# A change to a kernel

A Trainium2 kernel in raw Bass. Each change is traced through the code before it is run; then its result is given, and at the end why.

## The kernel

This version passes the check below. Parts that the changes do not touch are left out, as marked.

~~~python
from contextlib import ExitStack
import concourse.bass as bass
from concourse import mybir
F32 = mybir.dt.float32
BF16 = mybir.dt.bfloat16
I32 = mybir.dt.int32
U32 = mybir.dt.uint32
ALU = mybir.AluOpType
ACT = mybir.ActivationFunctionType
AX_X = mybir.AxisListType.X
P = 128
LN_EPS = 1e-5
# ... lines 13 to 15 left out
TOPK_FLOOR = 1e-9
TOPK = 2
RSQRT_SEED = float(0x5F3759DF)
ROW = 132
ROW_PLACE = 128
def tower_kernel(nc, x, emb, pos, g1, b1, conv_w, conv_b, g2, b2, Wq, Wk, Wv, Wr, br, W1, fb1, W2, fb2, out):
    SEQS, L = x.shape
    ROWS_EMB, D = emb.shape
    TAPS = conv_w.shape[0]
    EXPERTS, _, HID = W1.shape
    assert L == P and D == P and HID == 2 * P
    T = SEQS * L
    GS = 4
    GROUPS = SEQS // GS
    N = GS * L
    PAD = TAPS - 1
# ... lines 32 to 34 left out
    FULL = TOPK * T // P
# ... lines 36 to 40 left out
    parts = nc.dram_tensor("parts", [TOPK * T, D], F32).ap()
    with ExitStack() as ctx:
        def sb(name, shape, dt=F32):
            return ctx.enter_context(nc.sbuf_tensor(name, shape, dt))
        def sem(name):
            return ctx.enter_context(nc.semaphore(name))
        bank = [ctx.enter_context(nc.psum_tensor(f"bank{i}", [P, 512], F32)) for i in range(8)]
        ids_i = sb("ids_i", [SEQS, L], I32)
        ids_f = sb("ids_f", [SEQS, 4, L])
        ids_b = sb("ids_b", [SEQS, L], BF16)
        emb_sb = sb("emb_sb", [ROWS_EMB, D])
        pos_sb = sb("pos_sb", [P, D])
        rows4 = sb("rows4", [4, P])
        cols4 = sb("cols4", [P, 4])
        convw_sb = sb("convw_sb", [P, TAPS, 2 * D])
        wqkv = sb("wqkv", [P, 3, D])
        wqkvT = sb("wqkvT", [P, 3, D])
# ... lines 58 to 64 stand in the diff
        fb2_bc = sb("fb2_bc", [P, EXPERTS, D])
        ident = sb("ident", [P, P])
        ident_b = sb("ident_b", [P, P], BF16)
# ... lines 68 to 75 left out
        onehot = sb("onehot", [ROWS_EMB, GROUPS, N])
        work_a = sb("work_a", [P, GROUPS, N])
        work_b = sb("work_b", [P, GROUPS, N])
        work_c = sb("work_c", [P, GROUPS, N])
        work_d = sb("work_d", [P, GROUPS, N])
        x1T = sb("x1T", [P, GROUPS, GS, PAD + L])
        h0 = sb("h0", [P, GROUPS, N])
        h1 = sb("h1", [P, GROUPS, N])
# ... lines 84 to 86 left out
        routed = sb("routed", [P, GROUPS, N], BF16)
        stage = sb("stage", [P, TOPK, GROUPS, GS, ROW])
        LNS = 4
# ... lines 90 to 108 stand in the diff
        zeros_e = sb("zeros_e", [P, EXPERTS])
        tiles_upto = sb("tiles_upto", [P, EXPERTS])
        skip_rows = sb("skip_rows", [P, EXPERTS])
# ... lines 112 to 114 left out
        tile_w = sb("tile_w", [P, FULL], I32)
        tile_skip = sb("tile_skip", [P, FULL])
        tile_row_f = sb("tile_row_f", [P, FULL])
        tile_row = sb("tile_row", [P, FULL], I32)
        tail_row = sb("tail_row", [P, EXPERTS], I32)
# ... lines 120 to 124 left out
        y_sb = work_a[:].rearrange("p g (s d) -> p (g s) d", d=D)
        ids_in, emb_in, rows_in, conv_in, qkv_in = map(sem, ("ids_in", "emb_in", "rows_in", "conv_in", "qkv_in"))
        gb2_in, router_in, w1_in, w2_in, fb_in = map(sem, ("gb2_in", "router_in", "w1_in", "w2_in", "fb_in"))
        consts_ready = sem("consts_ready")
        pool_chain, dve_chain = sem("pool_chain"), sem("dve_chain")
# ... lines 130 to 145 stand in the diff
        xt_in = [sem(f"xt_in{i}") for i in range(U)]
        placed = [sem(f"placed{i}") for i in range(U)]
        t_xT_psum, t_xT, t_h_psum, t_h, t_act, t_actT_psum, t_actT, t_y_psum, t_y = map(
            sem, ("t_xT_psum", "t_xT", "t_h_psum", "t_h", "t_act", "t_actT_psum", "t_actT", "t_y_psum", "t_y"))
        parts_in = [sem(f"parts_in{g}") for g in range(GROUPS)]
        base_ready, y_out, stored = sem("base_ready"), sem("y_out"), sem("stored")
        def blocks(ap, s):
# ... lines 153 to 167 stand in the diff
            for step in range(TILES + max(TILE_STEPS.values())):
                for name, run in program.items():
                    if 0 <= step - TILE_STEPS[name] < TILES:
                        run(step - TILE_STEPS[name])
        def experts_of(eng):
            of = {}
            def load_expert(j):
                if j < FULL:
                    e = eng.value_load(tile_w[0:1, j:j + 1], min_val=0, max_val=EXPERTS - 1)
                    of[j] = bass.ds(e, 1)
                else:
                    of[j] = slice(j - FULL, j - FULL + 1)
# ... lines 180 to 187 stand in the diff
        block = ctx.enter_context(nc.Block())
        @block.sync
        def _(sp):
            sp.dma_start(ids_i[:], x).then_inc(ids_in, 16)
            sp.dma_start(emb_sb[:], emb).then_inc(emb_in, 16)
            sp.dma_start(pos_sb[:], pos).then_inc(emb_in, 16)
            for i, row in enumerate((g1, b1, conv_b[0:D], conv_b[D:2 * D])):
                sp.dma_start(rows4[i:i + 1, :], row.rearrange("(o n) -> o n", o=1)).then_inc(rows_in, 16)
            sp.dma_start(convw_sb[:], conv_w.rearrange("w i o -> i w o")).then_inc(conv_in, 16)
            for i, w in enumerate((Wq, Wk, Wv)):
                sp.dma_start(wqkv[:, i, :], w).then_inc(qkv_in, 16)
# ... lines 199 to 205 stand in the diff
                         fb1.rearrange("e h -> (e h)").partition_broadcast(P)).then_inc(fb_in, 16)
            sp.dma_start(fb2_bc[:].rearrange("p e d -> p (e d)"),
                         fb2.rearrange("e d -> (e d)").partition_broadcast(P)).then_inc(fb_in, 16)
            sp.wait_ge(consts_ready, 1)
            sp.dma_start(slots[DUMMY:DUMMY + P, :], zero_rows[:]).then_inc(dummy_out, 16)
            sp.wait_ge(count_ready, 1)
            for e in range(EXPERTS // 2):
                zero_fill(sp, e)
            sp.wait_ge(table_ready, 1)
            sp.wait_ge(dummy_out, 16)
            sp.wait_ge(rows_out, 16 * TOPK * SEQS)
            for j in range(TILES):
                u = j % U
                if j < FULL:
                    row = sp.value_load(tile_row[0:1, j:j + 1], min_val=0, max_val=DUMMY)
                else:
                    row = sp.value_load(tail_row[0:1, j - FULL:j - FULL + 1], min_val=0, max_val=DUMMY - P)
                if j == FULL:
                    sp.wait_ge(zeros_out, 16 * EXPERTS)
                if j >= U:
                    sp.wait_ge(placed[u], 16 * (j // U))
                sp.dma_start(xt[:, u, :], slots[bass.ds(row, P), :]).then_inc(xt_in[u], 16)
            for u in range(U):
                sp.wait_ge(placed[u], 16 * (TILES // U))
            both = parts.rearrange("(k b p) d -> k p b d", k=TOPK, p=P)
            for g in range(GROUPS):
                for k, buf in enumerate((work_a, work_b)):
                    sp.dma_start(by_seq(buf[:, g, :]), both[k, :, g * GS:(g + 1) * GS, :]).then_inc(parts_in[g], 16)
            tokens = out.rearrange("b t d -> t b d")
            for g in range(GROUPS):
                sp.wait_ge(y_out, g + 1)
                sp.dma_start(tokens[:, g * GS:(g + 1) * GS, :], by_seq(work_c[:, g, :])).then_inc(stored, 16)
            sp.wait_ge(stored, 16 * GROUPS)
        @block.gpsimd
        def _(pool):
            done = [0]
            def link(ins):
                done[0] += 1
                ins.then_inc(pool_chain, 1)
# ... lines 245 to 250 stand in the diff
            pool.memset(stage[:, :, :, :, D:], 0.0)
            pool.memset(chosen_sum[:, 0, :], 0.0)
            link(pool.memset(x1T[:], 0.0))
            link(pool.affine_select(out=ident[:], in_=ident[:], compare_op=ALU.not_equal, fill=1.0, base=0,
# ... lines 255 to 265 left out
                      allow_small_or_imprecise_dtypes=True)
            for k in range(TOPK):
                pool.iota(stage[:, k, :, :, ROW_PLACE:ROW_PLACE + 1].bitcast(I32), pattern=[[N, GROUPS], [P, GS], [0, 1]],
# ... lines 269 to 284 stand in the diff
            def scatter_rows(g):
                pool.wait_ge(staged, g + 1)
                pool.wait_ge(slots_ready, g + 1)
                for s in range(GS):
                    for k in range(TOPK):
                        pool.indirect_dma_start(
# ... lines 291 to 297 stand in the diff
                pool.wait_ge(t_y, j + 1)
                pool.indirect_dma_start(
                    out=parts, out_offset=bass.IndirectOffsetOnAxis(ap=xt[:, u, ROW_PLACE:ROW_PLACE + 1].bitcast(U32), axis=0),
# ... lines 301 to 303 left out
        def _(act):
            act.wait_ge(cols_psum, 1)
            act.activation(cols4[:, 0:2], bank[7][:, 0:2], ACT.Copy)
            act.activation(cols4[:, 2:4], bank[7][:, 2:4], ACT.Copy, scale=0.5).then_inc(cols_ready, 1)
            act.wait_ge(qkvT_psum, 1)
            act.activation(wqkvT[:].rearrange("p w n -> p (w n)"), bank[6][:, 0:3 * D], ACT.Copy).then_inc(qkvT_ready, 1)
            act.wait_ge(cols_ready, 1)
            def normalise(g, which, src, dst):
                act.wait_ge(ln_ready[which], g + 1)
                for s in range(GS):
                    last = act.activation(dst[s], src[s], ACT.Identity, scale=rs_work[:, which, g, 8, s:s + 1],
                                          bias=rs_work[:, which, g, 9, s:s + 1])
                last.then_inc(normed[which], 1)
# ... lines 317 to 323 stand in the diff
                               bias=cols4[:, 1:2]).then_inc(x1T_ready, 1)
            def gate(g):
                act.wait_ge(convg_psum, g + 1)
                act.activation(work["tanh"][:, g, :], bank[2][:], ACT.Tanh, scale=0.5,
                               bias=cols4[:, 3:4]).then_inc(tanh_ready, 1)
# ... lines 329 to 351 stand in the diff
            def evacuate_x(j):
                b = j % 2
                act.wait_ge(t_xT_psum, j + 1)
                act.activation(xtT[:, b, :], bank[b][:, 0:P], ACT.Copy).then_inc(t_xT, 1)
# ... lines 356 to 359 left out
            def evacuate_act(j):
                b = j % 2
                act.wait_ge(t_actT_psum, j + 1)
                act.activation(act_hT[:, b, :], bank[4 + b][:, 0:HID], ACT.Copy).then_inc(t_actT, 1)
            experts(evacuate_x=evacuate_x, evacuate_act=evacuate_act, gelu=gelu)
        @block.vector
        def _(dve):
            done = [0]
            def link(ins):
                done[0] += 1
                ins.then_inc(dve_chain, 1)
                dve.wait_ge(dve_chain, done[0])
            dve.wait_ge(ids_in, 16)
            link(dve.tensor_scalar(ids_f[:, 0, :], ids_i[:], 0.0, float(ROWS_EMB), ALU.is_lt, ALU.mult))
            link(dve.tensor_tensor(ids_f[:, 1, :], ids_f[:, 0, :], ids_i[:], ALU.add))
            dve.tensor_scalar(ids_b[:], ids_f[:, 1, :], 0.0, float(ROWS_EMB - 1), ALU.max,
                              ALU.min).then_inc(ids_ready, 1)
            dve.wait_ge(consts_ready, 1)
            for g in range(GROUPS):
# ... lines 379 to 429 stand in the diff
                dve.tensor_scalar(spike_k[:, g, :], bank[5][:], K_THRESH, None, ALU.is_ge)
                dve.tensor_scalar(spike_v[:, g, :], bank[6][:], V_THRESH, None, ALU.is_ge).then_inc(spikes_ready, 1)
            def route_mask(g):
                dve.wait_ge(score_psum, g + 1)
# ... lines 434 to 499 stand in the diff
            link(dve.tensor_scalar(tiles_i[:], count_i[:], P.bit_length() - 1, None, ALU.logical_shift_right))
            link(dve.tensor_copy(tiles_f[:], tiles_i[:]))
            dve.tensor_scalar(skip_rows[:], tiles_f[:], -float(P), float(REGION), ALU.mult, ALU.add)
            dve.scalar_tensor_tensor(out=tail_row[:], in0=tiles_f[:], scalar=float(P), in1=region_at[:], op0=ALU.mult,
                                     op1=ALU.add)
            link(dve.tensor_tensor_scan(tiles_upto[:], tiles_f[:], zeros_e[:], 0.0, ALU.add, ALU.add))
            every = [P, FULL, EXPERTS]
            link(dve.tensor_tensor(done_before[:], tile_id[:].unsqueeze(2).broadcast_to(every),
                                   tiles_upto[:].unsqueeze(1).broadcast_to(every), ALU.is_ge))
            dve.tensor_tensor(skipped[:], done_before[:], skip_rows[:].unsqueeze(1).broadcast_to(every), ALU.mult)
            link(dve.tensor_reduce(tile_expert[:], done_before[:], AX_X, ALU.add))
            link(dve.tensor_reduce(tile_skip[:], skipped[:], AX_X, ALU.add))
            dve.tensor_scalar(tile_w[:], tile_expert[:], float(EXPERTS - 1), None, ALU.min)
# ... lines 513 to 521 stand in the diff
            def add_b1(j):
                b = j % 2
                dve.wait_ge(t_h_psum, j + 1)
                dve.tensor_tensor(hid[:, b, :], bank[2 + b][:, 0:HID], flat(fb1_bc[:, expert_of(j), :]),
                                  ALU.add).then_inc(t_h, 1)
            def add_b2(j):
                u, b = j % U, j % 2
                dve.wait_ge(t_y_psum, j + 1)
                dve.tensor_tensor(y_sb[:, u, :], bank[6 + b][:, 0:D], flat(fb2_bc[:, expert_of(j), :]),
                                  ALU.add).then_inc(t_y, 1)
            experts(load_expert=load_expert, add_b2=add_b2, add_b1=add_b1)
            for g in range(GROUPS):
# ... lines 534 to 545 stand in the diff
        def _(pe):
            pe.wait_ge(consts_ready, 1)
            pe.wait_ge(ids_ready, 1)
            for g in range(GROUPS):
                for s in range(GS):
                    b = g * GS + s
                    last = pe.matmul(blocks(bank[2 + g][0:ROWS_EMB, :], s),
                                     ident_b[0:SEQS, b:b + 1].broadcast_to([SEQS, ROWS_EMB]), ids_b[:],
                                     start=True, stop=True)
                last.then_inc(ids_spread, 1)
            pe.wait_ge(rows_in, 64)
            pe.transpose(bank[7][:, 0:4], rows4[:], ident[0:4, 0:4]).then_inc(cols_psum, 1)
            pe.wait_ge(qkv_in, 48)
            pe.wait_ge(onehot_ready, GROUPS)
            for i in range(3):
                last = pe.transpose(bank[6][:, i * D:(i + 1) * D], wqkv[:, i, :], ident[:])
            last.then_inc(qkvT_psum, 1)
            def turn(dst, src):
                for s in range(GS):
                    last = pe.transpose(blocks(dst, s), src[s], ident[:])
                return last
            def parts_of(buf, g):
                return [blocks(buf[:, g, :], s) for s in range(GS)]
            def lookup(g):
                if g == 0:
                    pe.wait_ge(emb_in, 32)
# ... lines 572 to 579 stand in the diff
                turn(bank[0], parts_of(work["xhat"], g)).then_inc(xhatT_psum, 1)
            def conv(g):
                if g == 0:
                    pe.wait_ge(conv_in, 16)
                pe.wait_ge(x1T_ready, g + 1)
                for half, acc, free, full in ((1, bank[2], tanh_ready, convg_psum), (0, bank[3], a_ready, conva_psum)):
                    if g >= 1:
                        pe.wait_ge(free, g)
                    for w in range(TAPS):
# ... lines 589 to 599 stand in the diff
            def project(g):
                if g == 0:
# ... lines 602 to 608 stand in the diff
                pe.matmul(bank[5][:], wqkvT[:, 1, :], xaT, start=True, stop=True)
                for s in range(GS):
                    last = pe.matmul(blocks(bank[6], s), blocks(xaT, s), wqkvT[:, 2, :], start=True, stop=True)
                last.then_inc(qkv_psum, 1)
            def score(g):
                pe.wait_ge(spikes_ready, g + 1)
                for s in range(GS):
# ... lines 616 to 626 stand in the diff
                turn(bank[6], [stage[:, 0, g, s, 0:D] for s in range(GS)]).then_inc(xfT_psum, 1)
            def router(g):
                if g == 0:
                    pe.wait_ge(router_in, 32)
# ... lines 631 to 642 stand in the diff
                    behind = GS - 1 - s
                    pe.matmul(ranks[:, (s + 1) * EXPERTS:].rearrange("p (s e) -> p s e", e=EXPERTS), ones_b[:],
                              chosen_b[:, g, s * EXPERTS:(s + 1) * EXPERTS].unsqueeze(1)
                              .broadcast_to([P, behind, EXPERTS]), start=False, stop=False)
                pe.matmul(ranks.rearrange("p (s e) -> p s e", e=EXPERTS), ones_b[:],
                          chosen_sum[:, g, :].unsqueeze(1).broadcast_to([P, GS, EXPERTS]),
                          start=False, stop=True).then_inc(rank_psum, 1)
                if g == GROUPS - 1:
# ... lines 651 to 658 stand in the diff
            load_expert, expert_of = experts_of(pe)
            def turn_x(j):
                u, b = j % U, j % 2
                pe.wait_ge(xt_in[u], 16 * (j // U + 1))
                pe.transpose(bank[b][:, 0:P], xt[:, u, 0:D], ident[:]).then_inc(t_xT_psum, 1)
# ... lines 664 to 668 left out
            def turn_act(j):
                b = j % 2
                pe.wait_ge(t_act, j + 1)
                for c in range(2):
                    last = pe.transpose(bank[4 + b][:, c * P:(c + 1) * P], act_h[:, b, c * P:(c + 1) * P], ident[:])
                last.then_inc(t_actT_psum, 1)
            def second(j):
# ... lines 676 to 679 left out
                for c in range(2):
                    last = pe.matmul(bank[6 + b][:, 0:D], act_hT[:, b, c * P:(c + 1) * P],
                                     flat(w2_sb[:, expert_of(j), c, :]), start=(c == 0), stop=(c == 1))
                last.then_inc(t_y_psum, 1)
# ... lines 684 to 702 left out
~~~

## The check

Each version is built for the chip and then run in the instruction-level simulator with its race detector on. The run must end, and the outputs must be finite and agree with the reference within bounds. A version can fail by a data race, a semaphore race, a deadlock, NaN or inf, wrong values, a read of memory that it has not written, or a refusal by the build. The simulator fills memory that was never written with NaN and refuses most reads of bytes that still belong to an earlier tile.

## Change 1, to the kernel above

~~~diff
--- before.py
+++ after.py
@@ -58,7 +58,8 @@
         g2_bc = sb("g2_bc", [P, D])
         b2_bc = sb("b2_bc", [P, D])
         wr_sb = sb("wr_sb", [P, EXPERTS])
-        br_bc = sb("br_bc", [P, EXPERTS])
+        br_row = sb("br_row", [1, EXPERTS])
+        ones_row = sb("ones_row", [1, P])
         w1_sb = sb("w1_sb", [P, EXPERTS, HID])
         w2_sb = sb("w2_sb", [P, EXPERTS, 2, D])
         fb1_bc = sb("fb1_bc", [P, EXPERTS, HID])
@@ -90,19 +91,24 @@
         stats = sb("stats", [P, LNS, GROUPS, GS, 6])
         mean_var = sb("mean_var", [P, LNS, GROUPS, GS, 2])
         rs_work = sb("rs_work", [P, LNS, GROUPS, 10, GS])
-        probs = sb("probs", [P, GROUPS, 4, GS * EXPERTS])
-        row_stat = sb("row_stat", [P, GROUPS, 4, GS])
-        top8 = sb("top8", [P, GROUPS, GS, 8])
-        top8_at = sb("top8_at", [P, GROUPS, GS, 8], U32)
-        top_at = sb("top_at", [P, GROUPS, GS, TOPK])
+        logits = sb("logits", [P, GROUPS * GS, EXPERTS])
+        top8 = sb("top8", [P, GROUPS * GS, 8])
+        top8_at = sb("top8_at", [P, GROUPS * GS, 8], U32)
         chosen = sb("chosen", [P, GROUPS, TOPK, GS * EXPERTS])
         chosen_b = sb("chosen_b", [P, GROUPS, GS * EXPERTS], BF16)
+        group_sum = sb("group_sum", [P, GROUPS, EXPERTS])
         chosen_sum = sb("chosen_sum", [P, GROUPS + 1, EXPERTS], BF16)
-        rank_at = sb("rank_at", [P, GROUPS, 3, GS * EXPERTS])
+        rank_at = sb("rank_at", [P, GROUPS, GS * EXPERTS])
+        rank_of = sb("rank_of", [P, GROUPS, TOPK, GS * EXPERTS])
+        slot_f = sb("slot_f", [P, GROUPS, TOPK * GS])
         slot_of = sb("slot_of", [P, GROUPS, TOPK, GS], I32)
-        slot_f = sb("slot_f", [P, GROUPS, TOPK * GS])
-        w_work = sb("w_work", [P, GROUPS, 3, GS])
-        w_top = sb("w_top", [P, GROUPS, TOPK, GS])
+        shifted = sb("shifted", [P, GROUPS * GS, EXPERTS])
+        exps = sb("exps", [P, GROUPS * GS, EXPERTS])
+        top_shifted = sb("top_shifted", [P, GROUPS * GS, TOPK])
+        top_exps = sb("top_exps", [P, GROUPS * GS, TOPK])
+        top_probs = sb("top_probs", [P, GROUPS * GS, TOPK])
+        w_work = sb("w_work", [P, 5, GROUPS * GS])
+        w_top = sb("w_top", [P, GROUPS * GS, TOPK])
         count_i = sb("count_i", [P, EXPERTS], I32)
         tiles_i = sb("tiles_i", [P, EXPERTS], I32)
         tiles_f = sb("tiles_f", [P, EXPERTS])
@@ -130,16 +136,17 @@
         ids_ready, ids_spread, onehot_ready = map(sem, ("ids_ready", "ids_spread", "onehot_ready"))
         cols_psum, cols_ready, qkvT_psum, qkvT_ready = map(sem, ("cols_psum", "cols_ready", "qkvT_psum", "qkvT_ready"))
         x0_psum, x0_used = sem("x0_psum"), sem("x0_used")
+        stats_ready = [sem(f"stats{i}_ready") for i in range(LNS)]
         ln_ready = [sem(f"ln{i}_ready") for i in range(LNS)]
         normed = [sem(f"normed{i}") for i in range(LNS)]
         xhatT_psum, x1T_ready, convg_psum, conva_psum = map(sem, ("xhatT_psum", "x1T_ready", "convg_psum", "conva_psum"))
-        tanh_ready, a_ready, glu_ready, zT_ready, z_psum = map(sem, ("tanh_ready", "a_ready", "glu_ready", "zT_ready", "z_psum"))
-        scaled_ready, h0_ready = sem("scaled_ready"), sem("h0_ready")
+        tanh_ready, a_ready, glu_ready, z_psum, u_ready, h0_ready = map(
+            sem, ("tanh_ready", "a_ready", "glu_ready", "z_psum", "u_ready", "h0_ready"))
         xaT_psum, xaT_ready, qkv_psum, spikes_ready = map(sem, ("xaT_psum", "xaT_ready", "qkv_psum", "spikes_ready"))
         score_psum, routed_ready, attn_psum, h1_ready = map(sem, ("score_psum", "routed_ready", "attn_psum", "h1_ready"))
         xfT_psum, xfT_ready, logits_psum = map(sem, ("xfT_psum", "xfT_ready", "logits_psum"))
-        shifted_ready, exp_ready, chosen_ready, rank_psum, slots_ready = map(
-            sem, ("shifted_ready", "exp_ready", "chosen_ready", "rank_psum", "slots_ready"))
+        logits_ready, shifted_ready, exp_ready, chosen_ready, rank_psum, slots_ready = map(
+            sem, ("logits_ready", "shifted_ready", "exp_ready", "chosen_ready", "rank_psum", "slots_ready"))
         count_psum, count_ready, table_ready = map(sem, ("count_psum", "count_ready", "table_ready"))
         staged = sem("staged")
         rows_out, zeros_out, dummy_out = map(sem, ("rows_out", "zeros_out", "dummy_out"))
@@ -153,15 +160,33 @@
             return ap[:, s * P:(s + 1) * P]
         def by_seq(ap, n=P):
             return ap.rearrange("p (s n) -> p s n", n=n)
-        STAGES = ["x0", "ln0", "xhatT", "conv", "glu", "z", "ln1", "scale", "ln2", "xaT", "qkv",
-                  "score", "attn", "ln3", "xfT", "logits", "route", "rank"]
-        BEHIND = 4
-        def front(program):
-            for step in range(len(STAGES) + BEHIND * (GROUPS - 1)):
-                for g in range(GROUPS):
-                    at = step - BEHIND * g
-                    if 0 <= at < len(STAGES) and STAGES[at] in program:
-                        program[STAGES[at]](g)
+        STAGES = dict(x0=0, stats0=2, rsqrt0=3, ln0=6, xhatT=7, conv=9, glu=14, z=15, stats1=16, rsqrt1=17, h0=20,
+                      stats2=21, ln2=24, xaT=26, qkv=27, score=30, attn=31, stats3=32, ln3=34, xfT=36, logits=37,
+                      choose=38, rank=40, slot=41)
+        PERIOD = 16
+        def front(**program):
+            for _, g, stage in sorted((start + PERIOD * g, g, stage) for stage, start in STAGES.items()
+                                      for g in range(GROUPS)):
+                if stage in program:
+                    program[stage](g)
+        def rsqrt(eng, link, g, which):
+            var = mean_var[:, which, g, :, 1]
+            v, y, y2, h, q, z, a, b = (rs_work[:, which, g, i, :] for i in range(8))
+            link(eng.tensor_scalar(v, var, LN_EPS, None, ALU.add))
+            link(eng.tensor_scalar(y.bitcast(I32), v.bitcast(I32), -0.5, RSQRT_SEED, ALU.mult, ALU.add))
+            link(eng.tensor_tensor(y2, y, y, ALU.mult))
+            link(eng.tensor_tensor(h, y2, v, ALU.mult))
+            link(eng.scalar_tensor_tensor(out=q, in0=h, scalar=-10 / 3, in1=h, op0=ALU.add, op1=ALU.mult))
+            link(eng.scalar_tensor_tensor(out=z, in0=q, scalar=5.0, in1=y, op0=ALU.add, op1=ALU.mult))
+            link(eng.scalar_tensor_tensor(out=a, in0=z, scalar=-0.5 * 0.375 ** 3, in1=v, op0=ALU.mult, op1=ALU.mult))
+            link(eng.tensor_tensor(b, a, z, ALU.mult))
+            return eng.scalar_tensor_tensor(out=rstd(g, which), in0=b, scalar=1.5 * 0.375, in1=z, op0=ALU.add,
+                                            op1=ALU.mult)
+        def rstd(g, which):
+            return rs_work[:, which, g, 8, :]
+        def shift(eng, g, which):
+            return eng.scalar_tensor_tensor(out=rs_work[:, which, g, 9, :], in0=mean_var[:, which, g, :, 0], scalar=-1.0,
+                                            in1=rstd(g, which), op0=ALU.mult, op1=ALU.mult)
         TILE_STEPS = dict(load_expert=0, turn_x=0, evacuate_x=0, first=1, add_b1=1, gelu=2, turn_act=3,
                           evacuate_act=3, second=4, add_b2=4)
         def experts(**program):
@@ -180,8 +205,7 @@
             return load_expert, of.__getitem__
         def flat(ap):
             return ap.rearrange("p o n -> p (o n)")
-        work = dict(x0=work_a, xhat=work_b, tanh=work_c, a=work_d, glu=work_a, zT=work_b,
-                    zhat=work_c, scaled=work_d, xa=work_a, xaT=work_b, xfT=work_c)
+        work = dict(xhat=work_b, tanh=work_c, a=work_d, glu=work_a, u=work_c, xa=work_a, xaT=work_b, xfT=work_d)
         def zero_fill(eng, e):
             n = eng.value_load(count_i[0:1, e:e + 1], min_val=0, max_val=T)
             eng.dma_start(slots[bass.ds(n + e * REGION, P), :], zero_rows[:]).then_inc(zeros_out, 16)
@@ -199,7 +223,7 @@
             sp.dma_start(g2_bc[:], g2.partition_broadcast(P)).then_inc(gb2_in, 16)
             sp.dma_start(b2_bc[:], b2.partition_broadcast(P)).then_inc(gb2_in, 16)
             sp.dma_start(wr_sb[:], Wr).then_inc(router_in, 16)
-            sp.dma_start(br_bc[:], br.partition_broadcast(P)).then_inc(router_in, 16)
+            sp.dma_start(br_row[:], br.rearrange("(o n) -> o n", o=1)).then_inc(router_in, 16)
             sp.dma_start(w1_sb[:], W1.rearrange("e d h -> d e h")).then_inc(w1_in, 16)
             sp.dma_start(w2_sb[:], W2.rearrange("e (c p) d -> p e c d", p=P)).then_inc(w2_in, 16)
             sp.dma_start(fb1_bc[:].rearrange("p e h -> p (e h)"),
@@ -245,6 +269,7 @@
                 pool.wait_ge(pool_chain, done[0])
             pool.memset(ident[:], 0.0)
             pool.memset(ones_b[:], 1.0)
+            pool.memset(ones_row[:], 1.0)
             pool.memset(zero_rows[:], 0.0)
             pool.memset(zeros_e[:], 0.0)
             pool.memset(causal[:], 1.0)
@@ -269,16 +294,15 @@
                           base=k * T, channel_multiplier=1)
             pool.memset(zero_rows[:, ROW_PLACE:ROW_PLACE + 1].bitcast(I32), NOWHERE)
             pool.tensor_copy(ident_b[:], ident[:]).then_inc(consts_ready, 1)
-            def add_x1(g):
-                pool.wait_ge(glu_ready, g + 1)
-                pool.tensor_tensor(by_seq(work["zT"][:, g, :]), by_seq(work["glu"][:, g, :]),
-                                   x1T[:, g, :, PAD:], ALU.add).then_inc(zT_ready, 1)
-            def scale_g2(g):
-                if g == 0:
-                    pool.wait_ge(gb2_in, 32)
-                pool.wait_ge(normed[1], g + 1)
-                pool.tensor_tensor(by_seq(work["scaled"][:, g, :]), by_seq(work["zhat"][:, g, :]),
-                                   g2_bc[:].unsqueeze(1).broadcast_to([P, GS, D]), ALU.mult).then_inc(scaled_ready, 1)
+            def rsqrt_of(which):
+                def run(g):
+                    pool.wait_ge(stats_ready[which], g + 1)
+                    last = rsqrt(pool, link, g, which)
+                    if which == 0:
+                        link(last)
+                        last = shift(pool, g, which)
+                    last.then_inc(ln_ready[which], 1)
+                return run
             def copy_rows(g):
                 pool.wait_ge(normed[3], g + 1)
                 pool.tensor_copy(stage[:, 1, g, :, 0:D], stage[:, 0, g, :, 0:D]).then_inc(staged, 1)
@@ -291,7 +315,7 @@
                             out=slots, out_offset=bass.IndirectOffsetOnAxis(
                                 ap=slot_of[:, g, k, s:s + 1].bitcast(U32), axis=0),
                             in_=stage[:, k, g, s, :], in_offset=None).then_inc(rows_out, 16)
-            front(dict(glu=add_x1, scale=scale_g2, ln3=copy_rows, rank=scatter_rows))
+            front(rsqrt0=rsqrt_of(0), rsqrt1=rsqrt_of(1), ln3=copy_rows, slot=scatter_rows)
             last_place = pool.to_reg(TOPK * T - 1)
             for j in range(TILES):
                 u = j % U
@@ -317,7 +341,7 @@
             def parts_of(buf, g):
                 return [blocks(buf[:, g, :], s) for s in range(GS)]
             def norm_x0(g):
-                normalise(g, 0, parts_of(work["x0"], g), parts_of(work["xhat"], g))
+                normalise(g, 0, [blocks(bank[0], s) for s in range(GS)], parts_of(work["xhat"], g))
             def evacuate_x1T(g):
                 act.wait_ge(xhatT_psum, g + 1)
                 act.activation(x1T[:, g, :, PAD:], by_seq(bank[0][:]), ACT.Identity, scale=cols4[:, 0:1],
@@ -329,23 +353,22 @@
                 act.wait_ge(conva_psum, g + 1)
                 act.activation(work["a"][:, g, :], bank[3][:], ACT.Identity, scale=0.5,
                                bias=cols4[:, 2:3]).then_inc(a_ready, 1)
-            def norm_z(g):
-                normalise(g, 1, [blocks(bank[1], s) for s in range(GS)], parts_of(work["zhat"], g))
             def norm_h0(g):
                 normalise(g, 2, parts_of(h0, g), parts_of(work["xa"], g))
             def evacuate_xaT(g):
                 act.wait_ge(xaT_psum, g + 1)
                 act.activation(work["xaT"][:, g, :], bank[1][:], ACT.Copy).then_inc(xaT_ready, 1)
             def norm_h1(g):
-                normalise(g, 3, parts_of(h1, g), [stage[:, 0, g, s, 0:D] for s in range(GS)])
+                normalise(g, 3, [blocks(bank[4], s) for s in range(GS)], [stage[:, 0, g, s, 0:D] for s in range(GS)])
+                act.activation(h1[:, g, :], bank[4][:], ACT.Copy).then_inc(h1_ready, 1)
             def evacuate_xfT(g):
                 act.wait_ge(xfT_psum, g + 1)
                 act.activation(work["xfT"][:, g, :], bank[6][:], ACT.Copy).then_inc(xfT_ready, 1)
-            def exp_logits(g):
-                act.wait_ge(shifted_ready, g + 1)
-                act.activation(probs[:, g, 2, :], probs[:, g, 1, :], ACT.Exp).then_inc(exp_ready, 1)
-            front(dict(ln0=norm_x0, xhatT=evacuate_x1T, conv=gate, ln1=norm_z, ln2=norm_h0, xaT=evacuate_xaT,
-                       ln3=norm_h1, xfT=evacuate_xfT, route=exp_logits))
+            front(ln0=norm_x0, xhatT=evacuate_x1T, conv=gate, ln2=norm_h0, xaT=evacuate_xaT, ln3=norm_h1,
+                  xfT=evacuate_xfT)
+            act.wait_ge(shifted_ready, 1)
+            act.activation(exps[:], shifted[:], ACT.Exp)
+            act.activation(top_exps[:], top_shifted[:], ACT.Exp).then_inc(exp_ready, 1)
             act.wait_ge(count_ready, 1)
             for e in range(EXPERTS // 2, EXPERTS):
                 zero_fill(act, e)
@@ -379,51 +402,48 @@
                 dve.wait_ge(ids_spread, g + 1)
                 dve.tensor_scalar(onehot[:, g, :], bank[2 + g][0:ROWS_EMB, :], part_id[0:ROWS_EMB, :], None,
                                   ALU.is_equal).then_inc(onehot_ready, 1)
-            def rsqrt(g, which):
-                w = [rs_work[:, which, g, i, :] for i in range(10)]
-                var, mean = mean_var[:, which, g, :, 1], mean_var[:, which, g, :, 0]
-                v, y, y2, h, q, z, z2, c = w[:8]
-                link(dve.tensor_scalar(v, var, LN_EPS, None, ALU.add))
-                link(dve.tensor_scalar(y.bitcast(I32), v.bitcast(I32), -0.5, RSQRT_SEED, ALU.mult, ALU.add))
-                link(dve.tensor_tensor(y2, y, y, ALU.mult))
-                link(dve.tensor_tensor(h, y2, v, ALU.mult))
-                link(dve.scalar_tensor_tensor(out=q, in0=h, scalar=-10 / 3, in1=h, op0=ALU.add, op1=ALU.mult))
-                link(dve.scalar_tensor_tensor(out=z, in0=q, scalar=5.0, in1=y, op0=ALU.add, op1=ALU.mult))
-                link(dve.tensor_tensor(z2, z, z, ALU.mult))
-                link(dve.tensor_tensor(y2, z2, v, ALU.mult))
-                link(dve.tensor_scalar(c, y2, -0.5 * 0.375 ** 3, 1.5 * 0.375, ALU.mult, ALU.add))
-                link(dve.tensor_tensor(w[8], z, c, ALU.mult))
-                dve.scalar_tensor_tensor(out=w[9], in0=mean, scalar=-1.0, in1=w[8], op0=ALU.mult,
-                                         op1=ALU.mult).then_inc(ln_ready[which], 1)
             def layer_stats(g, which, src):
                 for s in range(GS):
                     last = dve.bn_stats(stats[:, which, g, s, :], blocks(src, s))
                 link(last)
                 for s in range(GS):
                     last = dve.bn_aggr(mean_var[:, which, g, s, :], stats[:, which, g, s, :])
-                link(last)
-                rsqrt(g, which)
-            def add_pos(g):
-                if g == 0:
-                    dve.wait_ge(emb_in, 32)
+                last.then_inc(stats_ready[which], 1)
+            def scale_and_shift(g, which):
+                dve.wait_ge(stats_ready[which], g + 1)
+                link(rsqrt(dve, link, g, which))
+                shift(dve, g, which).then_inc(ln_ready[which], 1)
+            def stats_x0(g):
                 dve.wait_ge(x0_psum, g + 1)
-                x0 = work["x0"][:, g, :]
-                link(dve.tensor_tensor(by_seq(x0), by_seq(bank[0][:]), pos_sb[:].unsqueeze(1).broadcast_to([P, GS, D]),
-                                       ALU.add))
-                layer_stats(g, 0, x0)
+                layer_stats(g, 0, bank[0])
             def glu(g):
                 dve.wait_ge(tanh_ready, g + 1)
                 dve.wait_ge(a_ready, g + 1)
                 dve.scalar_tensor_tensor(out=work["glu"][:, g, :], in0=work["tanh"][:, g, :], scalar=1.0,
                                          in1=work["a"][:, g, :], op0=ALU.add, op1=ALU.mult).then_inc(glu_ready, 1)
             def stats_z(g):
+                if g == 0:
+                    dve.wait_ge(gb2_in, 32)
                 dve.wait_ge(z_psum, g + 1)
                 layer_stats(g, 1, bank[1])
-            def add_b2(g):
-                dve.wait_ge(scaled_ready, g + 1)
-                link(dve.tensor_tensor(by_seq(h0[:, g, :]), by_seq(work["scaled"][:, g, :]),
-                                       b2_bc[:].unsqueeze(1).broadcast_to([P, GS, D]), ALU.add))
+                dve.wait_ge(stats_ready[1], g + 1)
+                for s in range(GS):
+                    last = dve.scalar_tensor_tensor(
+                        out=blocks(work["u"][:, g, :], s), in0=blocks(bank[1], s), scalar=mean_var[:, 1, g, s, 0:1],
+                        in1=g2_bc[:], op0=ALU.subtract, op1=ALU.mult)
+                last.then_inc(u_ready, 1)
+            def make_h0(g):
+                dve.wait_ge(u_ready, g + 1)
+                dve.wait_ge(ln_ready[1], g + 1)
+                for s in range(GS):
+                    last = dve.scalar_tensor_tensor(
+                        out=blocks(h0[:, g, :], s), in0=blocks(work["u"][:, g, :], s), scalar=rstd(g, 1)[:, s:s + 1],
+                        in1=b2_bc[:], op0=ALU.mult, op1=ALU.add)
+                last.then_inc(h0_ready, 1)
+            def stats_h0(g):
+                dve.wait_ge(h0_ready, g + 1)
                 layer_stats(g, 2, h0[:, g, :])
+                scale_and_shift(g, 2)
             def spikes(g):
                 dve.wait_ge(qkv_psum, g + 1)
                 dve.tensor_scalar(spike_q[:, g, :], bank[4][:], Q_THRESH, None, ALU.is_ge)
@@ -434,66 +454,47 @@
                 dve.scalar_tensor_tensor(out=by_seq(routed[:, g, :]), in0=by_seq(bank[5][:]), scalar=MASK_THRESH,
                                          in1=causal[:].unsqueeze(1).broadcast_to([P, GS, P]), op0=ALU.is_gt,
                                          op1=ALU.mult).then_inc(routed_ready, 1)
-            def add_attn(g):
+            def stats_h1(g):
                 dve.wait_ge(attn_psum, g + 1)
-                link(dve.tensor_tensor(h1[:, g, :], bank[4][:], h0[:, g, :], ALU.add))
-                layer_stats(g, 3, h1[:, g, :])
+                layer_stats(g, 3, bank[4])
+                scale_and_shift(g, 3)
             def by_expert(ap):
                 return ap.rearrange("p (s e) -> p s e", e=EXPERTS)
-            def over_experts(ap):
-                return ap.unsqueeze(2).broadcast_to([P, GS, EXPERTS])
-            def shift_logits(g):
-                if g == 0:
-                    dve.wait_ge(router_in, 32)
+            def choose(g):
                 dve.wait_ge(logits_psum, g + 1)
-                logits, shifted = by_expert(probs[:, g, 0, :]), by_expert(probs[:, g, 1, :])
-                link(dve.tensor_tensor(logits, by_expert(bank[7][:, 0:GS * EXPERTS]),
-                                       br_bc[:].unsqueeze(1).broadcast_to([P, GS, EXPERTS]), ALU.add))
-                link(dve.tensor_reduce(row_stat[:, g, 0, :], logits, AX_X, ALU.max))
-                dve.tensor_tensor(shifted, logits, over_experts(row_stat[:, g, 0, :]),
-                                  ALU.subtract).then_inc(shifted_ready, 1)
-            def choose(g):
-                dve.wait_ge(exp_ready, g + 1)
-                e, p = by_expert(probs[:, g, 2, :]), by_expert(probs[:, g, 3, :])
-                link(dve.tensor_reduce(row_stat[:, g, 1, :], e, AX_X, ALU.add))
-                link(dve.reciprocal(row_stat[:, g, 2, :], row_stat[:, g, 1, :]))
-                link(dve.tensor_tensor(p, e, over_experts(row_stat[:, g, 2, :]), ALU.mult))
-                for s in range(GS):
-                    last = dve.max(top8[:, g, s, :], p[:, s, :])
+                seqs = slice(g * GS, (g + 1) * GS)
+                link(dve.tensor_copy(logits[:, seqs, :], by_expert(bank[7][:, 0:GS * EXPERTS])))
+                for s in range(g * GS, (g + 1) * GS):
+                    last = dve.max(top8[:, s, :], logits[:, s, :])
                 link(last)
-                for s in range(GS):
-                    last = dve.max_index(top8_at[:, g, s, :], top8[:, g, s, :], p[:, s, :])
+                for s in range(g * GS, (g + 1) * GS):
+                    last = dve.max_index(top8_at[:, s, :], top8[:, s, :], logits[:, s, :])
                 link(last)
-                link(dve.tensor_copy(top_at[:, g, :, :], top8_at[:, g, :, 0:TOPK]))
                 for k in range(TOPK):
                     last = dve.tensor_tensor(by_expert(chosen[:, g, k, :]),
                                              expert_id[:].unsqueeze(1).broadcast_to([P, GS, EXPERTS]),
-                                             over_experts(top_at[:, g, :, k]), ALU.is_equal)
+                                             top8_at[:, seqs, k].unsqueeze(2).broadcast_to([P, GS, EXPERTS]),
+                                             ALU.is_equal)
                 link(last)
                 dve.tensor_tensor(chosen_b[:, g, :], chosen[:, g, 0, :], chosen[:, g, 1, :],
                                   ALU.add).then_inc(chosen_ready, 1)
-                link(dve.tensor_tensor(w_work[:, g, 0, :], top8[:, g, :, 0], top8[:, g, :, 1], ALU.add))
-                link(dve.tensor_scalar(w_work[:, g, 1, :], w_work[:, g, 0, :], TOPK_FLOOR, None, ALU.max))
-                link(dve.reciprocal(w_work[:, g, 2, :], w_work[:, g, 1, :]))
-                for k in range(TOPK):
-                    dve.tensor_tensor(w_top[:, g, k, :], top8[:, g, :, k], w_work[:, g, 2, :], ALU.mult)
+                dve.wait_ge(chosen_ready, 2 * g + 1)
                 counts = chosen_b[:, g, :].rearrange("p (s e) -> p e s", e=EXPERTS)
-                link(dve.tensor_reduce(rank_at[:, g, 2, 0:EXPERTS], counts, AX_X, ALU.add))
-                dve.tensor_tensor(chosen_sum[:, g + 1, :], rank_at[:, g, 2, 0:EXPERTS], chosen_sum[:, g, :],
+                link(dve.tensor_reduce(group_sum[:, g, :], counts, AX_X, ALU.add))
+                dve.tensor_tensor(chosen_sum[:, g + 1, :], group_sum[:, g, :], chosen_sum[:, g, :],
                                   ALU.add).then_inc(chosen_ready, 1)
             def slots_of(g):
                 dve.wait_ge(rank_psum, g + 1)
-                at = by_expert(rank_at[:, g, 0, :])
-                link(dve.tensor_tensor(at, by_expert(bank[7][:, 64:64 + GS * EXPERTS]),
+                link(dve.tensor_tensor(by_expert(rank_at[:, g, :]), by_expert(bank[7][:, 64:64 + GS * EXPERTS]),
                                        region_at[:].unsqueeze(1).broadcast_to([P, GS, EXPERTS]), ALU.add))
-                link(dve.tensor_tensor(rank_at[:, g, 1:3, :], chosen[:, g, :, :],
-                                       rank_at[:, g, 0:1, :].broadcast_to([P, TOPK, GS * EXPERTS]), ALU.mult))
-                link(dve.tensor_reduce(slot_f[:, g, :], rank_at[:, g, 1:3, :].rearrange("p k (s e) -> p (k s) e", e=EXPERTS),
+                link(dve.tensor_tensor(rank_of[:, g, :, :], chosen[:, g, :, :],
+                                       rank_at[:, g, :].unsqueeze(1).broadcast_to([P, TOPK, GS * EXPERTS]), ALU.mult))
+                link(dve.tensor_reduce(slot_f[:, g, :], rank_of[:, g, :, :].rearrange("p k (s e) -> p (k s) e", e=EXPERTS),
                                        AX_X, ALU.add))
                 dve.tensor_copy(slot_of[:, g, :, :].rearrange("p k s -> p (k s)"),
                                 slot_f[:, g, :]).then_inc(slots_ready, 1)
-            front(dict(x0=add_pos, glu=glu, z=stats_z, scale=add_b2, qkv=spikes, score=route_mask, attn=add_attn,
-                       logits=shift_logits, route=choose, rank=slots_of))
+            front(stats0=stats_x0, glu=glu, stats1=stats_z, h0=make_h0, stats2=stats_h0, qkv=spikes, score=route_mask,
+                  stats3=stats_h1, choose=choose, slot=slots_of)
             dve.wait_ge(count_psum, 1)
             dve.tensor_copy(count_i[:], bank[7][:, 128:128 + EXPERTS]).then_inc(count_ready, 1)
             dve.wait_ge(count_ready, 1)
@@ -513,9 +514,24 @@
             link(dve.scalar_tensor_tensor(out=tile_row_f[:], in0=tile_id[:], scalar=float(P), in1=tile_skip[:],
                                           op0=ALU.mult, op1=ALU.add))
             dve.tensor_scalar(tile_row[:], tile_row_f[:], float(DUMMY), None, ALU.min).then_inc(table_ready, 1)
+            largest = top8[:, :, 0:1]
+            dve.tensor_tensor(shifted[:], logits[:], largest.broadcast_to([P, GROUPS * GS, EXPERTS]), ALU.subtract)
+            dve.tensor_tensor(top_shifted[:], top8[:, :, 0:TOPK], largest.broadcast_to([P, GROUPS * GS, TOPK]),
+                              ALU.subtract).then_inc(shifted_ready, 1)
+            dve.wait_ge(h1_ready, GROUPS)
             for g in range(GROUPS):
                 last = dve.tensor_tensor(by_seq(h0[:, g, :]), by_seq(h1[:, g, :]), stage[:, 0, g, :, 0:D], ALU.add)
             last.then_inc(base_ready, 1)
+            dve.wait_ge(exp_ready, 1)
+            link(dve.tensor_reduce(w_work[:, 0, :], exps[:], AX_X, ALU.add))
+            link(dve.reciprocal(w_work[:, 1, :], w_work[:, 0, :]))
+            link(dve.tensor_tensor(top_probs[:], top_exps[:],
+                                   w_work[:, 1, :].unsqueeze(2).broadcast_to([P, GROUPS * GS, TOPK]), ALU.mult))
+            link(dve.tensor_tensor(w_work[:, 2, :], top_probs[:, :, 0], top_probs[:, :, 1], ALU.add))
+            link(dve.tensor_scalar(w_work[:, 3, :], w_work[:, 2, :], TOPK_FLOOR, None, ALU.max))
+            link(dve.reciprocal(w_work[:, 4, :], w_work[:, 3, :]))
+            link(dve.tensor_tensor(w_top[:], top_probs[:],
+                                   w_work[:, 4, :].unsqueeze(2).broadcast_to([P, GROUPS * GS, TOPK]), ALU.mult))
             dve.wait_ge(table_ready, 1)
             dve.wait_ge(fb_in, 32)
             load_expert, expert_of = experts_of(dve)
@@ -534,12 +550,12 @@
                 dve.wait_ge(parts_in[g], 32)
                 for s in range(GS):
                     link_last = dve.scalar_tensor_tensor(
-                        out=blocks(work_d[:, g, :], s), in0=blocks(work_a[:, g, :], s), scalar=w_top[:, g, 0, s:s + 1],
+                        out=blocks(work_d[:, g, :], s), in0=blocks(work_a[:, g, :], s), scalar=w_top[:, g * GS + s, 0:1],
                         in1=blocks(h0[:, g, :], s), op0=ALU.mult, op1=ALU.add)
                 link(link_last)
                 for s in range(GS):
                     last = dve.scalar_tensor_tensor(
-                        out=blocks(work_c[:, g, :], s), in0=blocks(work_b[:, g, :], s), scalar=w_top[:, g, 1, s:s + 1],
+                        out=blocks(work_c[:, g, :], s), in0=blocks(work_b[:, g, :], s), scalar=w_top[:, g * GS + s, 1:2],
                         in1=blocks(work_d[:, g, :], s), op0=ALU.mult, op1=ALU.add)
                 last.then_inc(y_out, 1)
         @block.tensor
@@ -572,8 +588,11 @@
                 pe.wait_ge(onehot_ready, g + 1)
                 if g >= 1:
                     pe.wait_ge(x1T_ready, g)
-                for s in range(GS):
-                    last = pe.matmul(blocks(bank[0], s), blocks(onehot[:, g, :], s), emb_sb[:], start=True, stop=True)
+                pe.matmul(by_seq(bank[0][:]), ident[:], pos_sb[:].unsqueeze(1).broadcast_to([P, GS, D]),
+                          start=True, stop=False)
+                for s in range(GS):
+                    last = pe.matmul(blocks(bank[0], s), blocks(onehot[:, g, :], s), emb_sb[:], start=False,
+                                     stop=(s == GS - 1))
                 last.then_inc(x0_psum, 1)
             def turn_xhat(g):
                 pe.wait_ge(normed[0], g + 1)
@@ -589,11 +608,16 @@
                         last = pe.matmul(by_seq(acc[:]), convw_sb[:, w, half * D:(half + 1) * D],
                                          x1T[:, g, :, w:w + L], start=(w == 0), stop=(w == TAPS - 1))
                     last.then_inc(full, 1)
-            def turn_z(g):
-                pe.wait_ge(zT_ready, g + 1)
                 if g >= 1:
                     pe.wait_ge(xaT_ready, g)
-                turn(bank[1], parts_of(work["zT"], g)).then_inc(z_psum, 1)
+                for s in range(GS):
+                    pe.matmul(blocks(bank[1], s), x1T[:, g, s, PAD:], ident[:], start=(s == 0), stop=False)
+            def add_glu(g):
+                pe.wait_ge(glu_ready, g + 1)
+                for s in range(GS):
+                    last = pe.matmul(blocks(bank[1], s), blocks(work["glu"][:, g, :], s), ident[:], start=False,
+                                     stop=(s == GS - 1))
+                last.then_inc(z_psum, 1)
             def turn_xa(g):
                 pe.wait_ge(normed[2], g + 1)
                 turn(bank[1], parts_of(work["xa"], g)).then_inc(xaT_psum, 1)
@@ -602,7 +626,7 @@
                     pe.wait_ge(qkvT_ready, 1)
                 pe.wait_ge(xaT_ready, g + 1)
                 if g >= 1:
-                    pe.wait_ge(ln_ready[3], g)
+                    pe.wait_ge(h1_ready, g)
                     pe.wait_ge(xfT_ready, g)
                 xaT = work["xaT"][:, g, :]
                 pe.matmul(bank[4][:], wqkvT[:, 0, :], xaT, start=True, stop=True)
@@ -616,11 +640,12 @@
                     last = pe.matmul(blocks(bank[5], s), blocks(spike_k[:, g, :], s), blocks(spike_q[:, g, :], s),
                                      start=True, stop=True)
                 last.then_inc(score_psum, 1)
+                pe.matmul(bank[4][:], ident[:], h0[:, g, :], start=True, stop=False)
             def attend(g):
                 pe.wait_ge(routed_ready, g + 1)
                 for s in range(GS):
                     last = pe.matmul(blocks(bank[4], s), blocks(routed[:, g, :], s), blocks(spike_v[:, g, :], s),
-                                     start=True, stop=True)
+                                     start=False, stop=(s == GS - 1))
                 last.then_inc(attn_psum, 1)
             def turn_xf(g):
                 pe.wait_ge(normed[3], g + 1)
@@ -631,12 +656,14 @@
                 pe.wait_ge(xfT_ready, g + 1)
                 if g >= 1:
                     pe.wait_ge(slots_ready, g)
+                pe.matmul(bank[7][:, 0:GS * EXPERTS].rearrange("p (s e) -> p s e", e=EXPERTS), ones_row[:],
+                          br_row[:].unsqueeze(1).broadcast_to([1, GS, EXPERTS]), start=True, stop=False)
                 for s in range(GS):
                     last = pe.matmul(bank[7][:, s * EXPERTS:(s + 1) * EXPERTS], blocks(work["xfT"][:, g, :], s),
-                                     wr_sb[:], start=True, stop=True)
+                                     wr_sb[:], start=False, stop=(s == GS - 1))
                 last.then_inc(logits_psum, 1)
             def rank(g):
-                pe.wait_ge(chosen_ready, 2 * g + 2)
+                pe.wait_ge(chosen_ready, 2 * g + 1)
                 ranks = bank[7][:, 64:64 + GS * EXPERTS]
                 pe.matmul(ranks, before_b[:], chosen_b[:, g, :], start=True, stop=False)
                 for s in range(GS - 1):
@@ -651,8 +678,8 @@
                     pe.wait_ge(slots_ready, GROUPS)
                     pe.matmul(bank[7][:, 128:128 + EXPERTS], ones_b[:], chosen_sum[:, GROUPS, :],
                               start=True, stop=True).then_inc(count_psum, 1)
-            front(dict(x0=lookup, xhatT=turn_xhat, conv=conv, z=turn_z, xaT=turn_xa, qkv=project, score=score,
-                       attn=attend, xfT=turn_xf, logits=router, rank=rank))
+            front(x0=lookup, xhatT=turn_xhat, conv=conv, z=add_glu, xaT=turn_xa, qkv=project, score=score, attn=attend,
+                  xfT=turn_xf, logits=router, rank=rank)
             pe.wait_ge(table_ready, 1)
             pe.wait_ge(w1_in, 16)
             pe.wait_ge(w2_in, 16)
~~~

### Trace

1. Hunks, in order.
   - Buffers: `br_bc` becomes `br_row` and `ones_row`. The router scratch is reshaped into `logits`, `top8`, `exps`, `top_exps`, `w_top` and others.
   - Semaphores: `stats_ready[0..3]`, `u_ready` and `logits_ready` are added; `zT_ready` and `scaled_ready` go.
   - Schedule: `STAGES` becomes a dict of start times with `PERIOD = 16`. `front` sorts `(start + PERIOD * g, g, stage)`. `rsqrt`, `rstd` and `shift` are shared by two engines.
   - `work` map: `u` is in `work_c`, `xfT` in `work_d`; `x0`, `zT`, `zhat` and `scaled` go.
   - sp: one row of `br` is loaded.
   - pool: `ones_row` memset; rsqrt for norms 0 and 1; `add_x1` and `scale_g2` go.
   - act: reads `bank[0]` and `bank[4]` for norms, copies `h1`, and runs one Exp pair at the end.
   - dve: `stats_*`, `make_h0`, `choose`, `slots_of`, late weights.
   - pe: position, x1, h0 and router-bias additions become accumulating matmuls in banks 0, 1, 4 and 7. `turn_z` is split between `conv` and `add_glu`. `rank` waits for `2 * g + 1`.

2. Router buffers. `br_row` is [1, EXPERTS], loaded with `router_in`; `pe.wait_ge(router_in, 32)` covers both loads. `ones_row` is set by pool before the `consts_ready` increment, and pe waits for that first. The bias matmul has K = 1, lhsT [1, 128] and output [128, GS*EXPERTS], so every partition receives the bias. This closes.

3. rsqrt algebra. Old: `c = z*z*v*(-0.5*0.375^3) + 1.5*0.375`, result `z*c`. New: `a = z*k*v`, `b = a*z`, result `(b + 1.5*0.375)*z`. These are the same expression. Slot 8 is rstd and slot 9 the shift, as `normalise` reads them. Each step is linked, on pool through `pool_chain`. All operands are SBUF, so pool meets no PSUM. Whether pool accepts `scalar_tensor_tensor` the Trainium skill does not say; it stays a small residue.

4. Bank 0. The pos matmul with `start=True` covers all 512 columns, and four `start=False` matmuls add the embeddings. The Trainium skill's PSUM page says that a matmul without `first_mm` adds where the bit is set, which the first one did. `emb_in` 32 covers `pos_sb`. act reads bank 0 only after `ln_ready[0]`, which follows the DVE statistics; `turn_xhat` waits for `normed[0]`; `lookup(g)` waits for `x1T_ready` g. This closes.

5. Bank 1, accumulation. In `conv`, `start=(s == 0)` clears the bits of the whole bank; s = 1..3 find clear bits and overwrite; `add_glu` adds. A write into bank 1 with `start=True` between `conv(g)` and `add_glu(g)` would spoil this. `turn_xa(g-1)` is the candidate, so its position in the order must be worked out.

6. Order on pe, from the sort, with `PERIOD = 16`. Group 0: x0 0, xhatT 7, conv 9, z 15, xaT 26, qkv 27, score 30. Group 1: x0 16, xhatT 23, conv 25, z 31. The merged list is x0(0), xhatT(0), conv(0), z(0), x0(1), xhatT(1), conv(1) at 25, xaT(0) at 26, qkv(0) at 27, and so on. In general conv(g) sits at 9 + 16g and xaT(g-1) at 10 + 16g, so conv(g) always comes one place earlier.

7. Which wait does `conv` hold? The diff deletes `def turn_z(g):` and its first wait, but the lines `if g >= 1:` / `pe.wait_ge(xaT_ready, g)` stay at the same indentation. They now belong to `conv`, after the loop over halves and before the x1 matmuls into `bank[1]`. `conv(1)` therefore waits for `xaT_ready` >= 1.

8. Who raises `xaT_ready` to 1? Only act's `evacuate_xaT(0)`, through `.then_inc(xaT_ready, 1)`. It first executes `act.wait_ge(xaT_psum, g + 1)`, that is 1. `xaT_psum` is raised by `turn_xa(0)`: `turn(bank[1], parts_of(work["xa"], g)).then_inc(xaT_psum, 1)`. By step 6 that transpose is behind `conv(1)` in pe's own stream. pe stands at a wait whose release needs a later pe instruction.

9. Could another path let pe go past? The two halves of `conv(1)` are issued before the wait, so act's `gate(1)` at 25 completes and act reaches `evacuate_xaT(0)` at 26, where it waits for `xaT_psum`. Pulling ahead does not help: the Trainium skill's TensorE page limits reordering to weight loads, with matmuls in program order, and the wait is in the same stream. No other instruction printed raises `xaT_ready`. The cycle is closed: pe at `xaT_ready` 1, act at `xaT_psum` 1.

10. Does group 1 exist? `GROUPS = SEQS // GS` with GS = 4, and the value of SEQS is not printed. The code has a per-group pipeline and `if g >= 1` waits throughout; `bank[2 + g]` with eight banks allows up to 6 groups. With GROUPS = 1 the cycle would not arise, but the grouping would be pointless. GROUPS >= 2 is far likelier.

11. Remaining back-waits. `project(1)` at 43 waits for `h1_ready` 1 and `xfT_ready` 1, from act at 34 and 36, whose pe sources are attn(0) at 31 and xfT(0) at 36, before 43. `router(1)` at 53 waits for `slots_ready` 1 from slot(0) at 41, fed by rank(0) at 40. `lookup(1)` at 16 needs xhatT(0) at 7. Only the `xaT_ready` wait looks forward.

12. `chosen_ready`. `rank(g)` waits for 2g + 1 and reads `chosen_sum[:, g]`, whose increment is number 2g; DVE itself waits for 2g + 1 before the next one, so 2g + 1 implies it. The final count reads `chosen_sum[:, GROUPS]` after `slots_ready` GROUPS, raised later on DVE, a strict FIFO. This closes.

13. Bank 4 and weights. `ident @ h0` starts bank 4 after `spikes_ready`, so DVE has read q; `attend` adds to it. act copies `h1` from bank 4, and `project(g+1)` waits for `h1_ready`. `shifted_ready` and `exp_ready` are raised once each and waited for at 1; DVE raises the first before waiting for the second. `u` overwrites tanh in `work_c` only after `glu` read it on the same engine. This closes.

14. Weighing. The one fault found is certain on every schedule once two groups exist: `conv(1)` waits for `xaT_ready` >= 1 ahead of `turn_xa(0)`, which alone can lead to it. The residue is pool's acceptance of `scalar_tensor_tensor` and the unprinted SEQS. The forecast is a deadlock at pe's second `conv`, with act held at `xaT_psum`.

Verdict before the run: it deadlocks (chance of passing: 4 in 100).

### Result

The version was refused by the build.

~~~text
ValueError: I-976: Engine Pool is invalid for TensorScalarPtr instruction. Must be DVE. A scalar_tensor_tensor runs only on the Vector engine (DVE), and the compiler refuses the program. Use nc.vector.scalar_tensor_tensor
  line 318, in _: front(rsqrt0=rsqrt_of(0), rsqrt1=rsqrt_of(1), ln3=copy_rows, slot=scatter_rows)
  line 171, in front: program[stage](g)
  line 300, in run: last = rsqrt(pool, link, g, which)
  line 179, in rsqrt: link(eng.scalar_tensor_tensor(out=q, in0=h, scalar=-10 / 3, in1=h, op0=ALU.add, op1=ALU.mult))
~~~

## Trying a fix

The build refuses `scalar_tensor_tensor` on engine Pool. By its traceback, line 318 runs `rsqrt0=rsqrt_of(0)` on pool, line 300 calls `rsqrt(pool, link, g, which)`, and line 179 issues the fused form for `q`. The change set this off by sharing `rsqrt` between two engines. The forms for `z`, `a` and the result, and the one in `shift`, would be refused next. Both helpers need `tensor_scalar` and `tensor_tensor` only, linked between dependent steps; this keeps the work on pool. Behind the refusal stands the wait of steps 7 and 8: with two groups, `conv(1)` at 25 waits for `xaT_ready`, which needs `turn_xa(0)` at 26. Wait and x1 matmuls belong in `add_glu`, at 31, which also stops `turn_xa(0)` overwriting them.

~~~diff
--- before.py
+++ after.py
@@ -177,15 +177,18 @@
             link(eng.tensor_tensor(y2, y, y, ALU.mult))
             link(eng.tensor_tensor(h, y2, v, ALU.mult))
-            link(eng.scalar_tensor_tensor(out=q, in0=h, scalar=-10 / 3, in1=h, op0=ALU.add, op1=ALU.mult))
-            link(eng.scalar_tensor_tensor(out=z, in0=q, scalar=5.0, in1=y, op0=ALU.add, op1=ALU.mult))
-            link(eng.scalar_tensor_tensor(out=a, in0=z, scalar=-0.5 * 0.375 ** 3, in1=v, op0=ALU.mult, op1=ALU.mult))
-            link(eng.tensor_tensor(b, a, z, ALU.mult))
-            return eng.scalar_tensor_tensor(out=rstd(g, which), in0=b, scalar=1.5 * 0.375, in1=z, op0=ALU.add,
-                                            op1=ALU.mult)
+            link(eng.tensor_scalar(y2, h, -10 / 3, None, ALU.add))
+            link(eng.tensor_tensor(q, y2, h, ALU.mult))
+            link(eng.tensor_scalar(h, q, 5.0, None, ALU.add))
+            link(eng.tensor_tensor(z, h, y, ALU.mult))
+            link(eng.tensor_tensor(a, z, z, ALU.mult))
+            link(eng.tensor_tensor(b, a, v, ALU.mult))
+            link(eng.tensor_scalar(q, b, -0.5 * 0.375 ** 3, 1.5 * 0.375, ALU.mult, ALU.add))
+            return eng.tensor_tensor(rstd(g, which), z, q, ALU.mult)
         def rstd(g, which):
             return rs_work[:, which, g, 8, :]
-        def shift(eng, g, which):
-            return eng.scalar_tensor_tensor(out=rs_work[:, which, g, 9, :], in0=mean_var[:, which, g, :, 0], scalar=-1.0,
-                                            in1=rstd(g, which), op0=ALU.mult, op1=ALU.mult)
+        def shift(eng, link, g, which):
+            minus_mean = rs_work[:, which, g, 7, :]
+            link(eng.tensor_scalar(minus_mean, mean_var[:, which, g, :, 0], -1.0, None, ALU.mult))
+            return eng.tensor_tensor(rs_work[:, which, g, 9, :], minus_mean, rstd(g, which), ALU.mult)
         TILE_STEPS = dict(load_expert=0, turn_x=0, evacuate_x=0, first=1, add_b1=1, gelu=2, turn_act=3,
                           evacuate_act=3, second=4, add_b2=4)
@@ -301,5 +304,5 @@
                     if which == 0:
                         link(last)
-                        last = shift(pool, g, which)
+                        last = shift(pool, link, g, which)
                     last.then_inc(ln_ready[which], 1)
                 return run
@@ -413,5 +416,5 @@
                 dve.wait_ge(stats_ready[which], g + 1)
                 link(rsqrt(dve, link, g, which))
-                shift(dve, g, which).then_inc(ln_ready[which], 1)
+                shift(dve, link, g, which).then_inc(ln_ready[which], 1)
             def stats_x0(g):
                 dve.wait_ge(x0_psum, g + 1)
@@ -609,9 +612,9 @@
                                          x1T[:, g, :, w:w + L], start=(w == 0), stop=(w == TAPS - 1))
                     last.then_inc(full, 1)
+            def add_glu(g):
                 if g >= 1:
                     pe.wait_ge(xaT_ready, g)
                 for s in range(GS):
                     pe.matmul(blocks(bank[1], s), x1T[:, g, s, PAD:], ident[:], start=(s == 0), stop=False)
-            def add_glu(g):
                 pe.wait_ge(glu_ready, g + 1)
                 for s in range(GS):
~~~

Pool already built the first four steps of `rsqrt`, so the unfused forms should build too. Reused scratch slots are rewritten only after a linked read, and `link` counts the added steps itself. At stage z, `xaT_ready` g comes from an earlier place, and bank 1 holds one sum at a time. The risks are partial `start=False` sums, rounding near the spike thresholds or the top-two choice, and a left-out line that rests on removed names. Passing is somewhat likelier than not. Chance of passing: 66 in 100.

The patched version passed the check.

The run confirms that the patched version builds and passes; it was not run on a chip. For the check the patch cures the refusal. DVE takes the unfused forms too, though only Pool needed them, and `conv` no longer issues the x1 matmuls ahead. The `add_glu` hunk was not tested alone. The try's "stops `turn_xa(0)` overwriting them" does not describe a fault that the failing version could reach: with two groups pe would stop at the wait, ahead of both the x1 matmuls of `conv(1)` and `turn_xa(0)`. The overwriting would arise if the wait alone were moved and the matmuls stayed in `conv`.

## Why change 1 failed

The rule that decides the case comes from the message: a `scalar_tensor_tensor` runs only on the Vector engine, so a helper that Pool shares may not contain one. Before the change `rsqrt` took no engine and issued every step on `dve`, and Pool's printed helpers held no such instruction.

A second rule rests on the code, since the refusal came first: a wait may not stand in an engine's stream ahead of the only instruction that can lead to the increment it needs. `turn_z` held the wait at a place behind xaT of the group before.

On a chip. The build refuses this version, so no program exists and nothing reaches a chip.

The trace in hindsight. Step 3 went wrong in its weighing. It saw pool run the shared `rsqrt` and left Pool's acceptance of `scalar_tensor_tensor` as a small residue. Every printed `scalar_tensor_tensor` before the change is a `dve.` call, and the old Pool helpers compute only with `tensor_tensor` and `tensor_copy`, apart from the indirect DMAs of `scatter_rows`. The change was thus the first printed use on a new engine. Step 14 also ranked a runtime hang above a question that the build answers first.

The deadlock of steps 5 to 9 was not run, because the refusal came earlier. By the code its reasoning holds if GROUPS is at least 2. The patched version does not have it: `add_glu` takes that wait at z=15, so group 1 reaches it at 31, after xaT(0) at 26. Its pass does not show that the hang would have occurred.

To carry over. When a helper is moved to another engine by an `eng` argument, check every instruction in it for that engine; `scalar_tensor_tensor` must be on the Vector engine, and a build refusal comes before any hang.
